# A change to a kernel

A Trainium2 kernel in raw Bass. Each change is traced through the code before it is run; then its result is given, and at the end why.

## The inputs

The reference program's inputs, by name, type and shape:

~~~text
L0_attn_a_x: float32 [2, 1024, 128]
L0_attn_a_W_qk: float32 [128, 2048]
L0_attn_a_W_out: float32 [1024, 128]
L0_attn_b_W_in: float32 [128, 512]
L0_attn_b_b_in: float32 [512]
L0_attn_b_conv_w: float32 [256, 3]
L0_attn_b_conv_b: float32 [256]
L0_attn_b_W_dt: float32 [256, 64]
L0_attn_b_b_dt: float32 [64]
L0_attn_b_W_B: float32 [256, 64]
L0_attn_b_b_B: float32 [64]
L0_attn_b_W_C: float32 [256, 64]
L0_attn_b_b_C: float32 [64]
L0_attn_b_W_si: float32 [64, 256]
L0_attn_b_b_si: float32 [256]
L0_attn_b_D: float32 [256]
L0_attn_b_W_out: float32 [256, 128]
L0_attn_b_b_out: float32 [128]
L0_ffn_gate_w: float32 [128, 16]
L0_ffn_gate_b: float32 [16]
L0_ffn_shared_wg: float32 [128, 64]
L0_ffn_shared_wu: float32 [128, 64]
L0_ffn_shared_wd: float32 [64, 128]
L0_ffn_experts_wg: float32 [16, 128, 64]
L0_ffn_experts_wu: float32 [16, 128, 64]
L0_ffn_experts_wd: float32 [16, 64, 128]
~~~

## The kernel

This version passes the check below. Parts that the changes do not touch are left out, as marked.

~~~python
from contextlib import ExitStack
import concourse.bass as bass
from concourse import mybir
FP32 = mybir.dt.float32
F32R = mybir.dt.float32r
BF16 = mybir.dt.bfloat16
I32 = mybir.dt.int32
ALU = mybir.AluOpType
ACT = mybir.ActivationFunctionType
AX = mybir.AxisListType
P = 128
BATCH, SEQ, D = 2, 1024, 128
TOKENS = BATCH * SEQ
TILES = TOKENS // P
BANK = 512
GROUPS = TOKENS // BANK
PER = BANK // P
# ... lines 18 to 25 left out
INNER, STATE, TAPS = 256, 64, 3
# ... lines 27 to 31 left out
class Scope:
# ... lines 33 to 39 left out
    def sb(self, name, shape, dt=FP32):
        return self.stack.enter_context(self.nc.sbuf_tensor(f"{self.tag}_{name}", shape, dt))
    def ps(self, name, n=1):
        banks = [self.stack.enter_context(self.nc.psum_tensor(f"{self.tag}_{name}{i}", [P, BANK], FP32))
                 for i in range(n)]
        return banks if n > 1 else banks[0]
    def sem(self, name):
        return self.stack.enter_context(self.nc.semaphore(f"{self.tag}_{name}"))
# ... lines 48 to 56 left out
def scale_rows(dve, out, x, moments, rstd, done):
    for t in range(x.shape[1]):
        last = dve.tensor_scalar(out[:, t, :], x[:, t, :], moments[:, t, 0:1], rstd[:, t:t + 1], ALU.subtract, ALU.mult)
    last.then_inc(done, 1)
def layernorm_transposed(nc, s, k, load, banks, xn, sync_first, vector_first, gpsimd_work):
# ... lines 62 to 75 left out
    def norm(eng, n):
        eng.wait_ge(inverted, n + 1)
        scale_rows(eng, grp(xn, n), grp(k.x, n), grp(moments, n), cols(rstd, n), normed)
# ... lines 79 to 83 left out
    def high_part(act, n):
        act.wait_ge(transposed, n + 1)
        act.activation(k.xhi[:, n * BANK:(n + 1) * BANK], tp[n % EARLY][:, :], ACT.Copy).then_inc(high, 1)
    def low_part(dve, n):
        dve.wait_ge(high, n + 1)
        c = slice(n * BANK, (n + 1) * BANK)
        dve.tensor_tensor(k.xlo[:, c], tp[n % EARLY][:, :], k.xhi[:, c].bitcast(FP32), ALU.subtract).then_inc(low, 1)
    with nc.Block() as block:
        @block.sync
        def _(sp):
# ... lines 94 to 96 left out
        def _(pool):
            gpsimd_work(pool)
        @block.vector
        def _(dve):
            count = [0]
            def statistics(n):
# ... lines 103 to 107 left out
            for n in range(EARLY):
                statistics(n)
            for n in range(EARLY):
                invert(n)
                norm(dve, n)
            for n in range(EARLY, GROUPS):
                statistics(n)
# ... lines 115 to 120 left out
        def _(act):
# ... lines 122 to 128 left out
        def _(pe):
# ... lines 130 to 136 left out
    return later(norm), later(turn), later(high_part), later(low_part), low
# ... lines 138 to 150 left out
BURST_OF = [max(r for r, b in enumerate(BURSTS) if any(s == slot for s, _ in b)) for slot in range(NSLOT)]
# ... lines 152 to 168 left out
def attention(nc, k, w_qk, load_x, load_w_out):
    uses = ring_uses()
    number = {use: i for i, use in enumerate(uses)}
    with Scope(nc, "at") as s:
# ... lines 173 to 175 left out
        probs = s.sb("probs", [P, 2, NSLOT * BANK])
        sums = k.x[:, :, :].rearrange("p t d -> p (t d)").rearrange("p (l q) -> p l q", l=2)
# ... lines 178 to 180 left out
        w_hi = [s.sb(f"w_hi{i}", [P, 2, P], F32R) for i in range(2)]
        w_lo = [s.sb(f"w_lo{i}", [P, 2, P], F32R) for i in range(2)]
        inv = [s.sb(f"inv{h}", [P, BANK]) for h in range(2)]
# ... lines 184 to 189 left out
        after_query = s.sb("after_query", [P, BANK])
        ring = [s.stack.enter_context(nc.psum_tensor(f"at_ring{i}", [P, 2, BANK], FP32)) for i in range(3)]
# ... lines 192 to 221 left out
        def at_slot(slot, seg=0):
            return slot * BANK + P * sum(b - a for _, a, b in SLOTS[slot][:seg])
# ... lines 224 to 232 left out
        def split_w(pool, p):
            pool.wait_ge(w_loaded, 16 * (p + 1))
            wait(pool, proj_ready, 4 * (p - 1))
            pool.tensor_copy(w_hi[p % 2][:, :, :], w_raw[:, :, :]).then_inc(w_split, 1)
            pool.wait_ge(w_split, 2 * p + 1)
            pool.tensor_tensor(w_lo[p % 2][:, :, :], w_raw[:, :, :], w_hi[p % 2][:, :, :].bitcast(FP32),
                               ALU.subtract).then_inc(w_split, 1)
        def set_up(pool):
# ... lines 241 to 246 left out
            pool.affine_select(out=after_query[:, BANK - P:BANK], in_=after_query[:, BANK - P:BANK], compare_op=ALU.is_ge,
# ... lines 248 to 265 left out
        with nc.Block() as block:
            @block.sync
            def _(sp):
# ... lines 269 to 274 left out
            def _(pool):
                def add_up(unit, n):
# ... lines 277 to 282 left out
                    def add(a, b, left, right):
                        return pool.tensor_tensor(sums[:, :, a * P:b * P], left, right, ALU.add)
                    def more(a, b, slot, seg):
                        return add(a, b, sums[:, :, a * P:b * P], part(slot, seg, a, b))
                    if n == 0:
                        done = add(1, 4, part(0, 0, 1, 4), part(1, 0, 1, 4))
                    elif n == 1:
                        done = pool.tensor_copy(sums[:, :, 0:P], part(0, 0, 0, 1))
# ... lines 291 to 294 left out
                    elif n == 4:
                        done = add(4, 8, part(3, 0, 4, 8), part(4, 0, 4, 8))
# ... lines 297 to 317 left out
            def _(act):
                def keys_high(unit):
# ... lines 320 to 323 left out
                    bank = pair("K", unit)[:, :, :].rearrange("p h c -> p (h c)")
                    act.activation(k_t, bank, ACT.Copy).then_inc(kt_done, 1)
                    act.activation(kh[unit % 2][:, :], bank, ACT.Copy).then_inc(hi_done, 1)
                def queries_high(unit):
                    act.wait_ge(proj_ready, 2 * unit + 2)
                    bank = pair("Q", unit)[:, :, :].rearrange("p h c -> p (h c)")
                    act.activation(qh[unit % 2][:, :], bank, ACT.Copy).then_inc(hi_done, 1)
# ... lines 331 to 343 left out
                def exponentials(unit, slot):
# ... lines 345 to 348 left out
                    act.activation(probs[:, :, slot * BANK:(slot + 1) * BANK], pair("S", unit, slot)[:, :, :], ACT.Exp,
# ... lines 350 to 374 left out
            def _(dve):
                def queries_low(unit):
                    dve.wait_ge(hi_done, 2 * unit + 2)
                    bank = pair("Q", unit)[:, :, :].rearrange("p h c -> p (h c)")
                    dve.tensor_tensor(ql[unit % 2][:, :], bank, qh[unit % 2][:, :].bitcast(FP32), ALU.subtract)\
                       .then_inc(q_low, 1)
                def maxima(unit, m):
                    dve.wait_ge(max_ready, 2 * (NMAX * unit + m) + 2)
                    for i, a, b, at in MAX_FILLS[m]:
# ... lines 384 to 387 left out
                        for l in range(2):
                            sums_ps = pair("M", unit, m)[:, l, at:at + w]
                            last = dve.tensor_tensor_reduce(
                                out=sums_ps, in0=sums_ps, in1=after_query[:, BANK - w:BANK],
                                scale=1.0, scalar=MASKED, op0=ALU.add, op1=ALU.max,
# ... lines 393 to 398 left out
                def max_rows(unit):
                    dve.wait_ge(rows_ps_ready, 2 * unit + 2)
                    dve.tensor_tensor(m_rows[unit % 2][:, :].rearrange("r (i q) -> r i q", i=QT),
                                      misc[:, 0:P].unsqueeze(1).to_broadcast([P, QT, P]), bcast(neg_pick[:, :], P), ALU.mult)\
                       .then_inc(rows_done, 1)
                def scale_out(g, half):
                    dve.wait_ge(inv_done, 2 * g + half + 1)
                    dve.wait_ge(av_done, 2 * (NBURST * g + (NBURST if half else 1)))
                    at = (g // BATCH) * TOKENS + (g % BATCH) * SEQ + half * BANK
                    dve.tensor_tensor(k.attn_t[:, at:at + BANK], out_ps[:, :], inv[half][:, :], ALU.mult)\
# ... lines 409 to 442 left out
            def _(pe):
                def project(unit, what):
# ... lines 445 to 447 left out
                    for half in range(2):
                        at = (unit % BATCH) * SEQ + half * BANK
                        c, out = slice(at, at + BANK), pair(what, unit)[:, half, :]
                        pe.matmul(out, w_hi[p % 2][:, a, :], k.xhi[:, c], start=True, stop=False)
                        pe.matmul(out, w_hi[p % 2][:, a, :], k.xlo[:, c], start=False, stop=False)
                        last = pe.matmul(out, w_lo[p % 2][:, a, :], k.xhi[:, c], start=False, stop=True)
# ... lines 454 to 478 left out
                def scores(unit, slot):
# ... lines 480 to 485 left out
                    for seg, (j, a, b) in enumerate(SLOTS[slot]):
                        q, keys, o = slice(a * P, b * P), slice(j * P, (j + 1) * P), at_slot(slot, seg) - slot * BANK
                        to = [out[:, l, o:o + (b - a) * P] for l in range(2)]
                        for l in range(2):
                            pe.matmul(to[l], kh[u][rows(l), keys], qh[u][rows(l), q], start=True, stop=False)
                        for l in range(2):
                            pe.matmul(to[l], kh[u][rows(l), keys], ql[u][rows(l), q], start=False, stop=False)
                        for l in range(2):
                            pe.matmul(to[l], kl[u][rows(l), keys], qh[u][rows(l), q], start=False, stop=False)
                        for h in range(2 if a == j else 0):
                            for l in range(2):
                                pe.matmul(to[l][:, 0:P], mask2[rows(l), h, :], eye2[rows(l), h, :], start=False, stop=False)
                        for l in range(2):
                            last = pe.matmul(to[l], ones_r[rows(l), :], m_rows[u][rows(l), q], start=False, stop=True)
                            if seg + 1 == len(SLOTS[slot]):
                                last.then_inc(scores_ready, 1)
                def outputs(g, r):
# ... lines 503 to 507 left out
                    pe.wait_ge(exp_done, NSLOT * g + max(slot for slot, _ in BURSTS[r]) + 1)
# ... lines 509 to 518 left out
                def denominators(g, half):
# ... lines 520 to 523 left out
                    for l in range(2):
                        pe.matmul(misc[rows(l), :], ones[:, :], sums[:, l, half * BANK:(half + 1) * BANK],
# ... lines 526 to 566 left out
PREPARE = dict(statistics=-21, root=-17, norm=-16, residual=-15, turn=-14, high=-13,
               low=-13, logits=-10, sigmoid=-9, natural=-8, route1=-8, route2=-7, route3=-6, turn_w=-5, w_high=-5)
FINISH = dict(add_up=0, statistics=2, root=4, norm=4, turn=6, high=7, low=7)
SOURCE_TILES = [[-23, -22.8, -22.6, -22.4], [-20, -19, -18, -13.5], [-13.4, -9, -7.9, -7.8], [-4.9, -4.8, -4.7, -4.6]]
SOURCE_ADDED = [-22, -12.5, -5.5, -1.3]
SECOND = dict(norm=-5.8, turn=-4.5)
ORDER = ["source", "add_up", "sigmoid"] + [p for p in PREPARE if p != "sigmoid"]
def agenda(pieces, with_finish, tiles=False):
    found = []
    for n in range(GROUPS):
        for piece in pieces:
            if piece == "source":
                found += [(at, piece, n, t) for t, at in enumerate(SOURCE_TILES[n])] if tiles else \
                    [(SOURCE_ADDED[n], piece, n, 0)]
            if piece in PREPARE:
                at = PREPARE[piece] + STEPS * n
                if piece == "root" and n == 1:
# ... lines 584 to 590 left out
class GroupNorm:
    def __init__(self, s, tag):
        self.xn = s.sb(f"{tag}_xn", [P, PER, D])
        self.stats, self.moments = s.sb(f"{tag}_stats", [P, PER, 6]), s.sb(f"{tag}_moments", [P, PER, 2])
        self.sd, self.rstd = [s.sb(f"{tag}_{n}", [P, PER]) for n in ("sd", "rstd")]
        self.small, self.varied, self.rooted, self.normed, self.turned, self.high, self.low = [
            s.sem(f"{tag}_{n}") for n in ("small", "varied", "rooted", "normed", "turned", "high", "low")]
    def statistics(self, dve, n, x):
        row_statistics(dve, self.stats, self.moments, x, self.small, 2 * n, self.varied)
    def norm(self, dve, n, x):
        dve.wait_ge(self.rooted, n + 1)
        dve.reciprocal(self.rstd[:, :], self.sd[:, :]).then_inc(self.small, 1)
        dve.wait_ge(self.small, 2 * n + 2)
        wait(dve, self.turned, n)
        scale_rows(dve, self.xn, x, self.moments, self.rstd, self.normed)
    def low_part(self, dve, n, lo, hi, bank):
        dve.wait_ge(self.high, n + 1)
        dve.tensor_tensor(lo, bank[:, :], hi.bitcast(FP32), ALU.subtract).then_inc(self.low, 1)
    def root(self, act, n, eps):
        act.wait_ge(self.varied, n + 1)
        act.activation(self.sd[:, :], self.moments[:, :, 1], ACT.Sqrt, bias=eps[:, :]).then_inc(self.rooted, 1)
    def high_part(self, act, n, hi, bank):
        act.wait_ge(self.turned, n + 1)
        act.activation(hi, bank[:, :], ACT.Copy).then_inc(self.high, 1)
    def turn(self, pe, n, bank, ident):
        pe.wait_ge(self.normed, n + 1)
        for t in range(PER):
            last = pe.transpose(bank[:, t * P:(t + 1) * P], self.xn[:, t, :], ident[:, :])
        last.then_inc(self.turned, 1)
def mixture(nc, tag, k, f, source, source_ready=None, load_x=None, weights=None, next_norm=False, store=None, ahead_of=None, first=None):
    with Scope(nc, tag) as s:
        g_ps, u_ps, acc, misc = s.ps("g", RING), s.ps("u", RING), s.ps("acc"), s.ps("misc", 2)
        src_ps = [g_ps[0], g_ps[1], u_ps[0], u_ps[1]]
        gate = [s.sb(f"gate{r}", [P, BANK]) for r in range(BUFS)]
        prod = [s.sb(f"prod{r}", [P, BANK]) for r in range(BUFS)]
        hid = [s.sb(f"hid{r}", [P, BANK]) for r in range(BUFS)]
        wb = [s.sb(f"wb{r}", [P, BANK]) for r in range(SPREAD)]
        wb_loaded = [s.sem(f"wb_loaded{r}") for r in range(SPREAD)]
        g_ready, u_ready = s.sem("g_ready"), s.sem("u_ready")
        gated, weighted = s.sem("gated"), s.sem("weighted")
        hid_ready, down_done, acc_used, stored = s.sem("hid_ready"), s.sem("down_done"), s.sem("acc_used"), s.sem("stored")
        x_loaded = [s.sem(f"x_loaded{n}") for n in range(GROUPS if load_x else 0)]
        sourced, added, summed = s.sem("sourced"), s.sem("added"), s.sem("summed")
        before, after = first or GroupNorm(s, "before"), GroupNorm(s, "after") if next_norm else None
        early = 1 if first else 0
        score_t = s.sb("score_t", [EXPERTS, BANK])
        full = [P, PER, EXPERTS]
        sc, w = s.sb("sc", full), s.sb("w", full)
        top, at_top = s.sb("top", [P, PER, 8]), s.sb("at_top", [P, PER, 8], mybir.dt.uint32)
        at_f, share = s.sb("at_f", [P, 2, PER]), s.sb("share", [P, 2, PER])
        picked, parts = s.sb("picked", [P, 2, PER, EXPERTS]), s.sb("parts", [P, 2, PER, EXPERTS])
        den, rec = s.sb("den", [P, PER]), s.sb("rec", [P, PER])
        logit_ready, scored, nat_ready, nat_read = [s.sem(n) for n in ("logit_ready", "scored", "nat_ready", "nat_read")]
        route_step, w_ready, wt_ready, wt_done, wt_stored = [
            s.sem(n) for n in ("route_step", "w_ready", "wt_ready", "wt_done", "wt_stored")]
        wt_far = nc.dram_tensor(f"{tag}_wt_far", [2, EXPERTS, BANK], FP32)
        if weights:
            raw = {n: s.sb(f"raw_{n}", [P, EXPERTS + 2, INTER]) for n in ("wg", "wu")}
            gate_raw = s.sb("gate_raw", [P, EXPERTS])
            iota_i = s.sb("iota_i", full, I32)
            loaded, split, padded, low_split, iota_made = [
                s.sem(n) for n in ("loaded", "split", "padded", "low_split", "iota_made")]
        def grp(t, n):
            return t[:, n * PER:(n + 1) * PER, :]
        def cols(n):
# ... lines 656 to 662 stand in the diff
                while todo and todo[0][0] <= g:
                    emit(*todo.pop(0)[1:])
                if g == -1:
                    step(None)
            step(NSTEPS)
            for item in todo:
                emit(*item[1:])
        with nc.Block() as block:
            @block.tensor
            def _(pe):
                def up(out, hi, lo, st, n):
                    wh = hi[:, 2 * st:2 * st + 2, :].rearrange("p e i -> p (e i)")
                    wl = lo[:, 2 * st:2 * st + 2, :].rearrange("p e i -> p (e i)")
                    pe.matmul(out[:, :], wh, k.xhi[:, cols(n)], start=True, stop=False)
                    pe.matmul(out[:, :], wh, k.xlo[:, cols(n)], start=False, stop=False)
                    return pe.matmul(out[:, :], wl, k.xhi[:, cols(n)], start=False, stop=True)
                def down(g):
                    n, st = divmod(g, STEPS)
                    pe.wait_ge(hid_ready, g + 1)
                    if st == 0:
                        wait(pe, acc_used, n)
                    for t in range(PER):
                        last = pe.matmul(acc[:, t * P:(t + 1) * P], hid[g % BUFS][:, t * P:(t + 1) * P],
                                         f.wd[:, st, :], start=(st == 0 and t == 0), stop=(st == LAST),
                                         skip_group_check=True)
                    last.then_inc(down_done, 1)
                def step(g):
                    if g is None:
                        pe.wait_ge(added, 3 - early)
                        if weights:
                            pe.wait_ge(low_split, 3)
# ... lines 694 to 701 left out
                    if g == 1:
                        pe.wait_ge(added, GROUPS - early)
# ... lines 704 to 707 left out
                    if g == 0:
                        emit("logits", 1, "first")
                    if g > 1:
                        down(g - 2)
                def emit(piece, n, kind):
                    if piece == "source":
                        if source_ready and n == 0 and kind == 0:
                            source_ready(pe)
                        last = source(pe, n * PER + kind, src_ps[n][:, kind * P:(kind + 1) * P])
# ... lines 717 to 728 left out
                    elif piece == "logits" and (n != 1 or kind == "first"):
# ... lines 730 to 734 left out
                        pe.matmul(o, f.gate_hi[:, :], k.xhi[:, cols(n)], start=True, stop=False)
                        pe.matmul(o, f.gate_hi[:, :], k.xlo[:, cols(n)], start=False, stop=False)
                        pe.matmul(o, f.gate_lo[:, :], k.xhi[:, cols(n)], start=False, stop=True)\
# ... lines 738 to 751 left out
                interleave(("source", "turn", "logits", "natural", "turn_w"), emit, step, tiles=True)
            @block.scalar
            def _(act):
                def step(g):
                    if g is None or g == NSTEPS:
# ... lines 757 to 760 left out
                def emit(piece, n, kind):
                    norm = before if kind == "prepare" else after
                    if piece == "root":
                        norm.root(act, n, k.eps)
                        if ahead_of and n == 1 and norm is after:
                            ahead_of.split_high(act)
                        if n == 0 and norm is before:
                            act.preload_act_table_set("sigmoid_and_others")
                    elif piece == "high":
                        norm.high_part(act, n, k.xhi[:, cols(n)], misc[0])
                        if weights and n == 0 and norm is before:
# ... lines 772 to 776 left out
                        if n == 1 and norm is before:
# ... lines 778 to 787 left out
                interleave(("root", "high", "sigmoid", "w_high"), emit, step)
            @block.vector
            def _(dve):
# ... lines 791 to 795 left out
                def step(g):
                    if g is None or g == NSTEPS:
# ... lines 798 to 807 left out
                    dve.tensor_tensor(hid[r][:, :], left[:, :], u_ps[g % RING][:, :], ALU.mult).then_inc(hid_ready, 1)
                def emit(piece, n, kind):
                    norm = before if kind == "prepare" else after
                    if piece == "source":
                        dve.wait_ge(sourced, n + 1 - early)
                        if load_x:
                            dve.wait_ge(x_loaded[n], 16)
                        dve.tensor_tensor(grp(k.x, n), grp(k.x, n),
                                          src_ps[n][:, :].rearrange("p (t d) -> p t d", t=PER), ALU.add)\
                           .then_inc(added, 1)
                    elif piece == "statistics":
                        if norm is before:
                            dve.wait_ge(added, n + 1 - early)
                        else:
                            dve.wait_ge(acc_used, n + 1)
                        norm.statistics(dve, n, grp(k.x, n))
                    elif piece == "norm":
                        if norm is before:
                            wait(dve, summed, n)
                        norm.norm(dve, n, grp(k.x, n))
                        if ahead_of and n == 1 and norm is after:
                            ahead_of.split_low(dve)
                    elif piece == "low":
                        norm.low_part(dve, n, k.xlo[:, cols(n)], k.xhi[:, cols(n)], misc[0])
                        if weights and n == 0 and norm is before:
# ... lines 833 to 835 left out
                    elif piece == "route1":
# ... lines 837 to 846 left out
                        dve.tensor_tensor(den[:, :], top[:, :, 0], top[:, :, 1], ALU.add)
# ... lines 848 to 850 left out
                    elif piece == "route2":
                        dve.tensor_copy(at_f[:, :, :], at_top[:, :, 0:2].rearrange("p t r -> p r t"))
                        then(dve.reciprocal(rec[:, :], den[:, :]))
                        dve.tensor_tensor(share[:, :, :], top[:, :, 0:2].rearrange("p t r -> p r t"),
                                          rec[:, :].unsqueeze(1).to_broadcast([P, 2, PER]), ALU.mult)
                        then(dve.tensor_tensor(picked[:, :, :, :], f.iota[:, :, :].unsqueeze(1).to_broadcast([P, 2, PER, EXPERTS]),
                                               at_f[:, :, :].unsqueeze(3).to_broadcast([P, 2, PER, EXPERTS]), ALU.is_equal))
                    elif piece == "route3":
                        then(dve.tensor_tensor(parts[:, :, :, :], picked[:, :, :, :],
                                               share[:, :, :].unsqueeze(3).to_broadcast([P, 2, PER, EXPERTS]), ALU.mult))
                        wait(dve, wt_ready, n)
                        dve.tensor_tensor(w[:, :, :], parts[:, 0, :, :], parts[:, 1, :, :], ALU.add).then_inc(w_ready, 1)
# ... lines 863 to 867 left out
                    elif piece == "add_up":
                        dve.wait_ge(down_done, STEPS * (n + 1))
                        dve.wait_ge(summed, n + 1)
                        dve.tensor_tensor(grp(k.x, n), grp(k.xr, n),
                                          acc[:, :].rearrange("p (t d) -> p t d", t=PER), ALU.add).then_inc(acc_used, 1)
                interleave(("source", "statistics", "norm", "low", "route1", "route2", "route3", "add_up"),
                           emit, step)
            @block.gpsimd
            def _(pool):
# ... lines 877 to 884 left out
                def step(g):
                    if g is None or g == NSTEPS:
                        return
                    n, st = divmod(g, STEPS)
                    if st < LAST:
# ... lines 890 to 893 left out
                        pool.tensor_tensor(prod[g % BUFS][:, :], gate[g % BUFS][:, :], wb[q % SPREAD][:, :], ALU.mult)\
                            .then_inc(weighted, 1)
                def emit(piece, n, kind):
# ... lines 897 to 900 left out
                    pool.tensor_tensor(grp(k.xr, n), grp(k.x, n), before.xn[:, :, :], ALU.add).then_inc(summed, 1)
                interleave(("residual",), emit, step)
            if True:
                @block.sync
                def _(sp):
# ... lines 906 to 927 left out
                    for n in range(GROUPS + 1):
# ... lines 929 to 934 left out
                        if n and store is not None:
# ... lines 936 to 939 left out
                    if store is not None:
                        sp.wait_ge(stored, 16 * GROUPS)
class StateSpaceWeights:
    def __init__(self, s, ins):
        KT = INNER // P
        self.ins, self.loaded, self.w_in_loaded = ins, s.sem("ssm_loaded"), s.sem("ssm_w_in_loaded")
        self.scaled, self.split = s.sem("ssm_scaled"), s.sem("ssm_split")
        self.w_main, self.tap_row = s.sb("w_main", [P, INNER]), s.sb("tap_row", [P, INNER, TAPS])
        self.b_row, self.edge = s.sb("b_row", [2, INNER]), s.sb("edge", [2, INNER])
        wide = [P, TAPS + 1, INNER]
        self.w_raw, self.w_hi, self.w_lo = s.sb("w_raw", wide), s.sb("w_hi", wide, F32R), s.sb("w_lo", wide, F32R)
        self.b_in = s.sb("b_in", [P, 2 * KT])
        self.conv_w, self.conv_b, self.skip = s.sb("conv_w", [P, KT, TAPS]), s.sb("conv_b", [P, KT]), s.sb("skip", [P, KT])
# ... lines 953 to 958 left out
    def load(self, sp):
# ... lines 960 to 967 left out
        sp.dma_start(self.w_raw[:, TAPS, :], ins["W_in"][:, INNER:2 * INNER]).then_inc(self.w_in_loaded, 16)
        sp.dma_start(self.tap_row[:, :, :].rearrange("p c t -> p (c t)"),
                     ins["conv_w"].rearrange("c t -> (c t)").partition_broadcast(P)).then_inc(self.w_in_loaded, 16)
        dma(self.b_row[:, :], ins["b_in"][0:INNER].partition_broadcast(2))
        dma(self.b_in[:, :], col(ins["b_in"]))
        dma(self.conv_w[:, :, :], ins["conv_w"].rearrange("(c p) t -> p c t", p=P))
        dma(self.conv_b[:, :], col(ins["conv_b"]))
        dma(self.skip[:, :], col(ins["D"]))
        for n in ("dt", "B", "C"):
            dma(self.w_s[n][:, :, :], ins[f"W_{n}"].rearrange("(c p) n -> p c n", p=P))
            for b in range(BATCH):
                dma(self.b_s[n][b * STATE:(b + 1) * STATE, :], ins[f"b_{n}"].rearrange("(p a) -> p a", a=1))
        for b in range(BATCH):
            dma(self.w_si[b * STATE:(b + 1) * STATE, :], ins["W_si"])
        dma(self.b_si[:, :], col(ins["b_si"]))
        dma(self.w_out[:, :, :], ins["W_out"].rearrange("(c p) n -> p c n", p=P))
        dma(self.b_out[:, :], ins["b_out"].partition_broadcast(P))
        sp.wait_ge(self.loaded, self.count)
    def scale_taps(self, pool):
        pool.wait_ge(self.w_in_loaded, 16 * 3)
        for t in range(TAPS):
            pool.tensor_tensor(self.w_raw[:, t, :], self.w_main[:, :], self.tap_row[:, :, t], ALU.mult)\
                .then_inc(self.scaled, 1)
    def split_high(self, act):
        act.wait_ge(self.scaled, TAPS)
        act.activation(self.w_hi[:, :, :], self.w_raw[:, :, :], ACT.Copy).then_inc(self.split, 1)
    def split_low(self, dve):
        dve.wait_ge(self.split, 1)
        dve.tensor_tensor(self.w_lo[:, :, :], self.w_raw[:, :, :], self.w_hi[:, :, :].bitcast(FP32), ALU.subtract)
SETS = BATCH * (INNER // P)
SSM_USES = [("main", i) for i in range(SETS)] + [("gate", 0), ("gate", 1)] + \
# ... lines 999 to 1004 stand in the diff
    with Scope(nc, "ss") as s:
        ring, st_ps, turn_ps = s.ps("ring", SSM_BANKS), s.ps("st", 3), s.ps("turn")
        w_s, b_s, w_si, b_si, b_out = v.w_s, v.b_s, v.w_si, v.b_si, v.b_out
        used = [0]
        def room(n):
            used[0] += n
            return k.attn_t[:, used[0] - n:used[0]]
        sg = [room(TOKENS) for _ in range(KT)]
        xs = [room(TOKENS) for _ in range(KT)]
        sig = [room(BANK) for _ in range(2)]
        dt_t, decay, drive, state, y = [s.sb(n, [P, SEQ]) for n in ("dt_t", "decay", "drive", "state", "y")]
        rows = PER * BATCH
        y_c = s.sb("y_c", [P, 2, rows, STATE])
        yt = s.sb("yt", [P, SEQ])
        stats, moments = s.sb("stats", [P, 2, rows, 6]), s.sb("moments", [P, 2, rows, 2])
        sd, rstd = [s.sb(n, [P, 2, rows]) for n in ("sd", "rstd")]
        late = GroupNorm(s, "late")
        main_ready, main_sig, xs_done = s.sem("main_ready"), s.sem("main_sig"), s.sem("xs_done")
        gate_ready, gate_done = s.sem("gate_ready"), s.sem("gate_done")
        link, edged, summed_up = s.sem("link"), s.sem("edged"), s.sem("summed_up")
        ssm_ready, dt_done, skipped = s.sem("ssm_ready"), s.sem("dt_done"), s.sem("skipped")
        y_done, nat_ready = s.sem("y_done"), s.sem("nat_ready")
        varied, rooted, normed, yt_ready, yt_done = [
            s.sem(n) for n in ("varied", "rooted", "normed", "yt_ready", "yt_done")]
        out_ready, closed = s.sem("out_ready"), s.sem("closed")
        first_z, sourced, biased, added = s.sem("first_z"), s.sem("sourced"), s.sem("biased"), s.sem("added")
        number = {use: i for i, use in enumerate(SSM_USES)}
        def bank(what, i):
            if (what, i) not in number:
                return st_ps[1 + i - SETS]
            return ring[number[(what, i)] % SSM_BANKS]
        def bank_free(pe, what, i):
            if (what, i) not in number:
                pe.wait_ge(y_done, 2)
                return
            at = number[(what, i)] - SSM_BANKS
            if at >= 0:
                before, j = SSM_USES[at]
                pe.wait_ge({"main": xs_done, "gate": gate_done, "out": closed}[before], j + 1)
        def tile(i):
            h, j = divmod(i, SETS)
            return h, j // KT, j % KT
        def out_tile(i):
            h, j = divmod(i, SETS)
            return h, j % BATCH, j // BATCH
        def tokens(b, h):
            return slice(b * SEQ + h * BANK, b * SEQ + (h + 1) * BANK)
        def half(h):
            return slice(h * BANK, (h + 1) * BANK)
        first_x = k.x[:, 0:PER, :]
        last_x = k.x[:, LATE * PER:(LATE + 1) * PER, :]
        last_cols = slice(LATE * BANK, (LATE + 1) * BANK)
        with nc.Block() as block:
            @block.gpsimd
            def _(pool):
                pool.wait_ge(v.loaded, v.count)
                pool.wait_ge(late.normed, 1)
                each = b_out[:, :].unsqueeze(1).to_broadcast([P, TILES, D])
                pool.tensor_tensor(k.x[:, :, :], k.x[:, :, :], each, ALU.add).then_inc(biased, 1)
                for i in range(2 * SETS):
                    h, b, c = tile(i)
# ... lines 1066 to 1074 stand in the diff
            def _(pe):
                def main(i):
                    h, b, c = tile(i)
                    bank_free(pe, "main", i)
                    out = bank("main", i)
                    if b * 2 + h == LATE:
                        pe.wait_ge(late.low, 1)
                    for t in reversed(range(TAPS)):
                        back = TAPS - 1 - t
                        skip = 2 if h == 0 and back else 0
                        at = b * SEQ + h * BANK
                        o, r = out[:, skip:BANK], slice(at + skip - back, at + BANK - back)
                        hi, lo = [w[:, t, c * P:(c + 1) * P] for w in (v.w_hi, v.w_lo)]
                        pe.matmul(o, hi, k.xhi[:, r], start=(back == 0), stop=False, skip_group_check=True)
                        pe.matmul(o, hi, k.xlo[:, r], start=False, stop=False, skip_group_check=True)
                        last = pe.matmul(o, lo, k.xhi[:, r], start=False, stop=(t == 0), skip_group_check=True)
                    if i == 0:
                        pe.wait_ge(edged, 2)
                    if h == 0:
                        for part in (k.xhi, k.xlo):
                            pe.matmul(out[:, 1:2], v.w_raw[:, 1, c * P:(c + 1) * P], part[:, b * SEQ:b * SEQ + 1].bitcast(FP32),
                                      start=False, stop=False, skip_group_check=True)
                        last = pe.matmul(out[:, 0:2], v.edge[:, c * P:(c + 1) * P], k.ident[0:2, 0:2], start=False, stop=True,
                                         skip_group_check=True)
                    last.then_inc(main_ready, 1)
                def gate(i):
                    h, b, c = tile(i)
                    bank_free(pe, "gate", i)
                    out, r = bank("gate", i)[:, :], tokens(b, h)
                    hi, lo = [w[:, TAPS, c * P:(c + 1) * P] for w in (v.w_hi, v.w_lo)]
                    pe.matmul(out, hi, k.xhi[:, r], start=True, stop=False)
                    pe.matmul(out, hi, k.xlo[:, r], start=False, stop=False)
                    pe.matmul(out, lo, k.xhi[:, r], start=False, stop=True).then_inc(gate_ready, 1)
                def states(h):
                    if h:
                        pe.wait_ge(y_done, h)
                    for q, name in enumerate(("dt", "B", "C")):
                        for b in range(BATCH):
                            if q == 0:
                                pe.wait_ge(xs_done, SETS * h + KT * (b + 1))
                            for c in range(KT):
                                last = pe.matmul(st_ps[q][b * STATE:(b + 1) * STATE, :], w_s[name][:, c, :],
                                                 xs[c][:, tokens(b, h)], start=(c == 0), stop=(c == KT - 1))
                        last.then_inc(ssm_ready, 1)
                def turn_y(h):
                    pe.wait_ge(y_done, h + 1)
                    if h:
                        pe.wait_ge(yt_done, h)
                    else:
                        pe.wait_ge(late.low, 1)
                    for t in range(PER):
                        at = (h * PER + t) * P
                        last = pe.transpose(turn_ps[:, t * P:(t + 1) * P], y[:, at:at + P], k.ident[:, :])
                    last.then_inc(nat_ready, 1)
                def turn_back(h):
                    pe.wait_ge(normed, h + 1)
                    for t in range(PER):
                        last = pe.transpose(turn_ps[:, t * P:(t + 1) * P],
                                            y_c[:, h, 2 * t:2 * t + 2, :].rearrange("p b s -> p (b s)"), k.ident[:, :])
                    last.then_inc(yt_ready, 1)
                def outputs(half_of):
                    pe.wait_ge(yt_done, half_of + 1)
                    for i in range(SETS * half_of, SETS * (half_of + 1)):
                        h, b, c = out_tile(i)
                        bank_free(pe, "out", i)
# ... lines 1140 to 1145 stand in the diff
                    for t in range(PER):
                        last = source(pe, t, st_ps[0][:, t * P:(t + 1) * P])
                    last.then_inc(sourced, 1)
                main(0)
                main(1)
                late.turn(pe, 0, turn_ps, k.ident)
                main(2)
                main(3)
                gate(0)
                gate(1)
                states(0)
                main(4)
                turn_y(0)
                main(5)
                main(6)
                turn_back(0)
                main(7)
                outputs(0)
                states(1)
                first_source()
                turn_y(1)
                for i in range(2, 2 * SETS - 1):
                    gate(i)
# ... lines 1169 to 1174 stand in the diff
                    _, _, c = tile(i)
                    act.wait_ge(main_ready, i + 1)
                    if i == 0:
                        act.wait_ge(summed_up, 4)
                    wait(act, xs_done, i - 1)
                    act.activation(sig[i % 2], bank("main", i)[:, :], ACT.Sigmoid, bias=v.bias[:, c:c + 1])\
                       .then_inc(main_sig, 1)
                def use_gate(i):
                    h, b, c = tile(i)
                    act.wait_ge(gate_ready, i + 1)
                    act.activation(sg[c][:, tokens(b, h)], bank("gate", i)[:, :], ACT.Sigmoid,
                                   bias=v.b_in[:, KT + c:KT + c + 1]).then_inc(gate_done, 1)
                def steps(h):
                    act.wait_ge(ssm_ready, 3 * h + 1)
                    act.activation(dt_t[:, half(h)], st_ps[0][:, :], ACT.Sigmoid, bias=b_s["dt"][:, :])\
                       .then_inc(dt_done, 1)
                def root(h):
                    act.preload_act_table_set("sqrt_and_others")
                    act.wait_ge(varied, h + 1)
                    act.activation(sd[:, h, :], moments[:, h, :, 1], ACT.Sqrt, bias=k.eps[:, :]).then_inc(rooted, 1)
                    act.preload_act_table_set("sigmoid_and_others")
                def copy(h):
                    act.wait_ge(yt_ready, h + 1)
                    act.activation(yt[:, half(h)], turn_ps[:, :], ACT.Copy).then_inc(yt_done, 1)
                act.preload_act_table_set("sqrt_and_others")
                late.root(act, 0, k.eps)
                act.preload_act_table_set("sigmoid_and_others")
                act.wait_ge(v.loaded, v.count)
                use_main(0)
                use_main(1)
                late.high_part(act, 0, k.xhi[:, last_cols], turn_ps)
# ... lines 1206 to 1211 left out
                root(0)
# ... lines 1213 to 1217 left out
                root(1)
# ... lines 1219 to 1221 left out
                for i in range(SETS, 2 * SETS):
                    use_gate(i)
                act.preload_act_table_set("sqrt_and_others")
                first.root(act, 0, k.eps)
                act.preload_act_table_set("sigmoid_and_others")
            @block.vector
            def _(dve):
# ... lines 1229 to 1233 left out
                def edges():
                    taps = v.tap_row[0:2, :, :]
                    dve.scalar_tensor_tensor(out=v.edge[:, :], in0=taps[:, :, 1], scalar=k.ident[0:2, 0:1],
                                             in1=taps[:, :, 0], op0=ALU.mult, op1=ALU.add).then_inc(edged, 1)
                    dve.wait_ge(edged, 1)
                    dve.scalar_tensor_tensor(out=v.edge[:, :], in0=v.edge[:, :], scalar=-1.0, in1=v.b_row[:, :],
                                             op0=ALU.mult, op1=ALU.mult).then_inc(edged, 1)
                def biases():
                    w = v.conv_w
                    dve.tensor_tensor(v.bias[:, :], w[:, :, 0], w[:, :, 1], ALU.add).then_inc(summed_up, 1)
                    dve.wait_ge(summed_up, 1)
                    dve.tensor_tensor(v.bias[:, :], v.bias[:, :], w[:, :, 2], ALU.add).then_inc(summed_up, 1)
                    dve.wait_ge(summed_up, 2)
                    dve.tensor_tensor(v.bias[:, :], v.bias[:, :], v.b_in[:, 0:KT], ALU.mult).then_inc(summed_up, 1)
                    dve.wait_ge(summed_up, 3)
                    dve.tensor_tensor(v.bias[:, :], v.bias[:, :], v.conv_b[:, :], ALU.add).then_inc(summed_up, 1)
                    dve.wait_ge(summed_up, 4)
                def silu(i):
                    h, b, c = tile(i)
                    dve.wait_ge(main_sig, i + 1)
                    dve.scalar_tensor_tensor(out=xs[c][:, tokens(b, h)], in0=bank("main", i)[:, :], scalar=v.bias[:, c:c + 1],
                                             in1=sig[i % 2], op0=ALU.add, op1=ALU.mult).then_inc(xs_done, 1)
                def scan(h):
                    r = half(h)
                    dve.wait_ge(dt_done, h + 1)
                    dve.tensor_scalar(decay[:, r], dt_t[:, r], -1.0, 1.0, ALU.mult, ALU.add)
                    dve.wait_ge(ssm_ready, 3 * h + 2)
                    then(dve.scalar_tensor_tensor(out=drive[:, r], in0=st_ps[1][:, :], scalar=b_s["B"][:, :],
                                                  in1=dt_t[:, r], op0=ALU.add, op1=ALU.mult))
                    first = 0.0 if h == 0 else state[:, BANK - 1:BANK]
                    then(dve.tensor_tensor_scan(state[:, r], decay[:, r], drive[:, r], first, ALU.mult, ALU.add))
                    dve.wait_ge(ssm_ready, 3 * h + 3)
                    dve.scalar_tensor_tensor(out=y[:, r], in0=st_ps[2][:, :], scalar=b_s["C"][:, :],
                                             in1=state[:, r], op0=ALU.add, op1=ALU.mult).then_inc(y_done, 1)
                natural = turn_ps[:, :].rearrange("p (t s) -> p t s", s=STATE)
                def statistics(h):
                    dve.wait_ge(nat_ready, h + 1)
                    count[0] = row_statistics(dve, stats[:, h, :, :], moments[:, h, :, :], natural, link, count[0], varied)
                def norm(h):
                    dve.wait_ge(varied, h + 1)
                    then(dve.tensor_tensor(y_c[:, h, :, :], natural, bcast(moments[:, h, :, 0], STATE), ALU.subtract))
                    dve.wait_ge(rooted, h + 1)
# ... lines 1276 to 1293 stand in the diff
                biases()
                late.norm(dve, 0, last_x)
                silu(0)
                silu(1)
                late.low_part(dve, 0, k.xlo[:, last_cols], k.xhi[:, last_cols], turn_ps)
                silu(2)
                silu(3)
                scan(0)
                statistics(0)
                silu(4)
                norm(0)
                silu(5)
                silu(6)
                silu(7)
                for i in range(SETS):
                    add_out(i)
                for i in (0, 2):
                    multiply(i, KT).then_inc(first_z, 1)
                scan(1)
                statistics(1)
                norm(1)
                dve.wait_ge(sourced, 1)
                dve.wait_ge(biased, 1)
                dve.tensor_tensor(first_x, first_x, st_ps[0][:, :].rearrange("p (t d) -> p t d", t=PER), ALU.add)\
# ... lines 1318 to 1328 stand in the diff
    x_view = ins["attn_a_x"].rearrange("b (t p) d -> p (b t) d", p=P)
    out_view = out.rearrange("b (t p) d -> p (b t) d", p=P)
    def pick(prefix):
        return {n[len(prefix):]: a for n, a in ins.items() if n.startswith(prefix)}
    with Scope(nc, "all") as s:
        k = Box()
        k.x = s.sb("x", [P, TILES, D])
        k.xhi = s.sb("xhi", [P, TOKENS], F32R)
        k.xlo = s.sb("xlo", [P, TOKENS], F32R)
        k.ident = s.sb("ident", [P, P])
        k.eps = s.sb("eps", [P, 1])
        k.ident_made = ident_made = s.sem("ident_made")
        with nc.Block() as block:
            @block.gpsimd
            def _(pool):
                pool.memset(k.eps[:, :], EPS).then_inc(ident_made, 1)
                pool.memset(k.ident[:, :], 0.0).then_inc(ident_made, 1)
                pool.wait_ge(ident_made, 2)
                pool.affine_select(out=k.ident[:, :], in_=k.ident[:, :], compare_op=ALU.not_equal, fill=1.0,
                                   base=0, pattern=[[-1, P]], channel_multiplier=1)
        def load_x(sp, sems):
            for n in range(GROUPS):
                sp.dma_start(k.x[:, n * PER:(n + 1) * PER, :], x_view[:, n * PER:(n + 1) * PER, :])\
                  .then_inc(sems[n], 16)
        with Scope(nc, "a1") as a1:
            k.attn_t = a1.sb("attn_t", [P, PAIRS * BATCH * SEQ])
            k.room = a1.sb("room", [P, PAIRS * D])
            w_out_loaded = a1.sem("w_out_loaded")
            def load_w_out(sp):
                sp.dma_start(k.room[:, :].rearrange("r (p n) -> r p n", p=PAIRS),
                             ins["attn_a_W_out"].rearrange("(p r) n -> r p n", r=P)).then_inc(w_out_loaded, 16)
# ... lines 1360 to 1362 left out
def rest(nc, k, r, ins, pick, load_x, w_out_loaded, out_view):
    KT = INNER // P
# ... lines 1365 to 1372 left out
    f.wt = r.sb("wt", [EXPERTS, BANK])
# ... lines 1374 to 1384 left out
    with Scope(nc, "m2w") as w:
# ... lines 1386 to 1391 left out
        first = GroupNorm(w, "first")
        state_space(nc, k, ssm, z, ssm_out, first)
        mixture(nc, "m2", k, f, ssm_out, store=out_view, first=first)
# ... lines 1395 to 1409 left out
~~~

## The check

Each version is built for the chip and then run in the instruction-level simulator with its race detector on. The run must end, and the outputs must be finite and agree with the reference within bounds. A version can fail by a data race, a semaphore race, a deadlock, NaN or inf, wrong values, a read of memory that it has not written, or a refusal by the build. The simulator fills memory that was never written with NaN and refuses most reads of bytes that still belong to an earlier tile.

## Change 1, to the kernel above

~~~diff
--- before.py
+++ after.py
@@ -656,7 +656,7 @@
             return slice(n * BANK, (n + 1) * BANK)
         def interleave(pieces, emit, step, tiles=False):
             todo = [item for item in agenda(pieces, next_norm, tiles)
-                    if item[2] >= early or item[1] not in ("source", "statistics", "root", "norm")]
+                    if item[2] >= early or item[1] not in ("source", "statistics", "root")]
             for g in range(-1, NSTEPS):
                 if g >= 0:
                     step(g)
@@ -999,6 +999,7 @@
     [("main", SETS + i) for i in range(SETS)] + [("out", i) for i in range(SETS)] + \
     [("gate", i) for i in range(2, 2 * SETS)] + [("out", SETS + i) for i in range(2, SETS)]
 SSM_BANKS = 4
+WARM = 13
 def state_space(nc, k, v, z, source, first):
     KT = INNER // P
     LATE = GROUPS - 1
@@ -1066,9 +1067,9 @@
                     pool.wait_ge(xs_done, i + 1)
                     pool.tensor_scalar(z[c][:, tokens(b, h)], xs[c][:, tokens(b, h)], v.skip[:, c:c + 1],
                                        b_si[:, c:c + 1], ALU.mult, ALU.add).then_inc(skipped, 1)
-                for i in (1, 3, SETS, SETS + 2):
+                for i, n in ((1, 2), (3, 4), (SETS, SETS + 1), (SETS + 2, SETS + 2)):
                     h, b, c = out_tile(i)
-                    pool.wait_ge(closed, i + 1)
+                    pool.wait_ge(closed, n)
                     pool.wait_ge(gate_done, SETS * (h + 1))
                     pool.tensor_tensor(z[c][:, tokens(b, h)], z[c][:, tokens(b, h)], sg[c][:, tokens(b, h)], ALU.mult)
             @block.tensor
@@ -1140,6 +1141,9 @@
                         r = slice(b * STATE, (b + 1) * STATE)
                         pe.matmul(bank("out", i)[:, :], w_si[r, c * P:(c + 1) * P], yt[r, half(h)],
                                   start=True, stop=True).then_inc(out_ready, 1)
+                def busy(n):
+                    for _ in range(n):
+                        pe.matmul(turn_ps[:, :], v.w_hi[:, TAPS, 0:P], k.xhi[:, 0:BANK], start=True, stop=True)
                 def first_source():
                     pe.wait_ge(first_z, KT)
                     pe.wait_ge(dt_done, 2)
@@ -1169,6 +1173,7 @@
                 turn_back(1)
                 gate(2 * SETS - 1)
                 outputs(1)
+                busy(WARM)
             @block.scalar
             def _(act):
                 def use_main(i):
@@ -1276,18 +1281,19 @@
                     then(dve.reciprocal(rstd[:, h, :], sd[:, h, :]))
                     dve.tensor_tensor(y_c[:, h, :, :], y_c[:, h, :, :], bcast(rstd[:, h, :], STATE), ALU.mult)\
                        .then_inc(normed, 1)
-                def add_out(i):
+                def add_out(i, to=None):
                     h, b, c = out_tile(i)
                     r = tokens(b, h)
                     dve.wait_ge(out_ready, i + 1)
                     dve.wait_ge(skipped, SETS * (h + 1))
-                    dve.tensor_tensor(z[c][:, r], z[c][:, r], bank("out", i)[:, :], ALU.add).then_inc(closed, 1)
-                def multiply(i, gates):
+                    dve.tensor_tensor(z[c][:, r] if to is None else to, z[c][:, r], bank("out", i)[:, :], ALU.add)\
+                       .then_inc(closed, 1)
+                def multiply(i, gates, added_up=None, sums=0):
                     h, b, c = out_tile(i)
                     r = tokens(b, h)
-                    dve.wait_ge(closed, i + 1)
+                    dve.wait_ge(closed, sums or i + 1)
                     dve.wait_ge(gate_done, gates)
-                    return dve.tensor_tensor(z[c][:, r], z[c][:, r], sg[c][:, r], ALU.mult)
+                    return dve.tensor_tensor(z[c][:, r], z[c][:, r] if added_up is None else added_up, sg[c][:, r], ALU.mult)
                 late.statistics(dve, 0, last_x)
                 dve.wait_ge(v.loaded, v.count)
                 edges()
@@ -1318,11 +1324,12 @@
                    .then_inc(added, 1)
                 dve.wait_ge(added, 1)
                 first.statistics(dve, 0, first_x)
-                for i in range(SETS, 2 * SETS):
+                for i in (SETS, SETS + 2):
                     add_out(i)
                 for i in (SETS + 1, SETS + 3):
-                    multiply(i, 2 * SETS)
-                first.norm(dve, 0, first_x)
+                    add_out(i, bank("out", i)[:, :])
+                for i in (SETS + 1, SETS + 3):
+                    multiply(i, 2 * SETS, bank("out", i)[:, :], 2 * SETS)
 class Box:
     pass
 def hybrid_block_kernel(nc, ins, out):
~~~

### Trace

1. Hunks in order.
 - `interleave` no longer drops `norm` with `n < early`, which touches `first.xn`, `first.rstd` and the semaphores `small`, `normed`.
 - `WARM = 13` is a new constant.
 - The pool loop over `z` waits on `closed` with new counts.
 - `busy(n)` adds matmuls into `turn_ps` that read `v.w_hi` and `k.xhi`, called after `outputs(1)`.
 - `add_out` gets a target `to`, and `multiply` gets a source `added_up` and a count `sums`.
 - The DVE tail issues `add_out` as 4, 6, 5, 7, with 5 and 7 writing their PSUM bank, then `multiply` 5 and 7. `first.norm` leaves `state_space`.

2. Hunk 1: is `norm` for n = 0 now done exactly once? `state_space` drops `first.norm(dve, 0, first_x)`. With `first` given, `early` is 1. The item ("norm", 0) passes the new filter, because its name is no longer in the excluded tuple. The m2 call gives no `next_norm`, so `after` is None and `before` is `first`. Only the DVE list names "norm". It is done once, by `norm.norm(dve, n, grp(k.x, n))`, and `grp(k.x, 0)` is the same `k.x[:, 0:PER, :]` as `first_x`.

3. Its waits. `wait(dve, summed, 0)` asks for zero. `dve.wait_ge(self.rooted, 1)` is met by `first.root(act, 0, k.eps)`, which remains in `state_space` and waits on `varied` from `first.statistics(dve, 0, first_x)`, also kept. The reciprocal raises `small`, and the wait is for 2. Statistics for n = 0 ran with base 0, and n = 1 uses base `2 * n` = 2, so the count follows the same pattern as n = 0 in a mixture without `first`. `turned` is asked for 0. `first` belongs to scope `w`, which encloses both calls, so its tiles survive.

4. Could statistics for n = 1 overwrite the single `moments` tile before norm 0 reads it? Norm 0 sits at -16. Statistics 1 sits at -21 + STEPS. The line setting STEPS is left out. `SOURCE_ADDED[1]` is -12.5, and statistics 1 on DVE waits `added` for n = 1, an increment made by DVE itself. That statistics must therefore come after -12.5 in the agenda, or the DVE queue would wait on itself even in the passing kernel. So norm 0 at -16 precedes it on DVE. Between them, statistics 1 writes `moments` after norm 0 has been issued on the same engine. Norms 0 and 1 in an `early = 0` mixture have that relation too, but that alone does not close it. What bears on it is `row_statistics(..., self.small, 2 * n, ...)`, whose body is left out. The printed engine order has the reads issued first, with the intervening source addition and its `added` wait between them.

5. Consumers of `first.xn`. PE `turn` waits `normed, 1` and reads `xn`. The pool residual reads `before.xn`; lines 897 to 900, where its wait would stand, are left out. PE's turn is explicit. Nothing printed between the blocks reads `xn`, and `k.x` group 0 is next overwritten by `add_up`, which waits `down_done` and `summed`, both downstream of norm 0. DVE does not block PE: norm 0 depends only on semaphores already raised in `state_space` and on `small` from its own reciprocal.

6. `busy(13)`: is `turn_ps` free? Its readers are ACT `copy(0)` and `copy(1)`, DVE `statistics` and `norm` for both halves, and the late group's high and low parts. `outputs(1)` begins with `pe.wait_ge(yt_done, 2)`, which `copy(1)` raises on its read of `turn_ps`. `turn_back(1)` waited `normed, 2`, raised by the last op of `norm(1)`. `turn_y(0)` waited `late.low, 1`. All readers are finished before the first busy matmul, and no later reader is printed.

7. Operands of `busy`: `v.w_hi[:, TAPS, 0:P]` is [128, 128] F32R, `k.xhi[:, 0:BANK]` is [128, 512] F32R, and the output is 512 fp32, one bank. Each has `start=True, stop=True`, so no open group is disturbed; `turn_ps` is a bank of its own. `gate(0)` reads the same weights and the same columns (tokens(0, 0) is 0 to 512), so the bytes are written. The only printed writer of `k.xhi` in this block is `last_cols`, columns 1536 to 2048.

8. Busy matmuls raise no semaphore. Does the next block's use of PSUM race with them? Other passing code ends a block this way: `affine_select` on `k.ident` has no increment and its result is read by other engines later, so the block's end must order unfinished compute work. Also PE MATMULs complete in program order by the Trainium skill's TensorE page, and mixture's readers of PSUM wait on later PE increments.

9. Pool counts. SETS is 2 × 256/128 = 4. `closed` is raised by add_out 0, 1, 2, 3 (1 to 4), then 4, 6, 5, 7 (5 to 8).
 - (1, 2): tile 1 is closed at 2.
 - (3, 4): tile 3 is closed at 4.
 - (4, 5): tile 4 is closed at 5.
 - (6, 6): tile 6 is closed at 6.
 Each count is met only after the wanted tile, since one engine makes all increments in order. `gate_done` is waited to 4, then 8. Pool writes tiles 4 and 6 (b = 0) and DVE writes 5 and 7 (b = 1), which are disjoint columns of `z`.

10. Who else counts `closed`? `bank_free` does, with `j + 1`. From `SSM_USES`: out 0 to 3 are uses 10 to 13, gates 2 to 7 are 14 to 19, out 6 and 7 are 20 and 21. Uses 14 to 17 follow out 0 to 3 and wait `closed` 1 to 4, in unchanged order. Uses 20 and 21 follow gates 4 and 5 and wait `gate_done` 5 and 6. Nothing reuses the bank of out 4 to 7, so the reordering breaks no reuse.

11. add_out 5: in0 is `z` in SBUF, in1 and out are `bank("out", 5)` = `st_ps[2]`. One PSUM tensor input and an fp32 PSUM write are legal on VectorE, and the in-place addresses coincide element by element. It waits `out_ready` 6; add_out 6 already waited 7. add_out 7 uses use 21, `ring[1]`, after `out_ready` 8. PE then writes only `turn_ps`; ACT may still read gates 6 and 7 in `ring[2]` and `ring[3]`. No bank is shared. `y_done` 2 freed `st_ps[2]` beforehand.

12. multiply 5 and 7: `dve.wait_ge(closed, 8)` covers both PSUM sums, a completed-write wait for the same-engine read. `gate_done` is 8. Result is (z + bank) × sg into `z`, with one PSUM input: the old value. For multiply 0 and 2, `sums or i + 1` gives 1 and 3, as before.

13. Progress: no new wait depends on something behind it. PE's `outputs(1)` never needs `closed` above 4, and pool's last needs 6, which DVE raises without pool. No cycle appears.

14. Weighing: no fault was found. The riskiest new access is the PSUM write of add_out 5 and 7 read back by `multiply`, closed by `dve.wait_ge(closed, sums or i + 1)` with 8. Left-out lines (the residual's wait, `row_statistics`) leave a small doubt. The forecast is a pass.

Verdict before the run: it passes the check (chance of passing: 88 in 100).

### Result

The version passed the check. It also gave the right result on a Trainium2 chip.

## Why change 1 passed

A near version failed with a data race:

~~~text
RaceCondition: Single-core race (core 0)
READ(ss_st2) without proper synchronization with prior op WRITE(ss_st2) which is DVE instruction #1026, but this READ is only synchronized with DVE instructions through #1025.
Prior Instruction I-8760 : DVE TensorTensor wait:S[ss_skipped]>=8 out=[dt.float32@ss_st2_set:[[512, 128], [1, 512]]] in=[dt.float32@m2w_z0_set+1536:[[2048, 128], [1, 512]], dt.float32@ss_st2_set:[[512, 128], [1, 512]]] op=AluOpType.add  update:S[ss_closed]++1
[cut]
~~~

From that version to this one:

~~~diff
--- before.py
+++ after.py
@@ -1289,8 +1289,8 @@
                     dve.tensor_tensor(z[c][:, r] if to is None else to, z[c][:, r], bank("out", i)[:, :], ALU.add)\
                        .then_inc(closed, 1)
-                def multiply(i, gates, added_up=None):
+                def multiply(i, gates, added_up=None, sums=0):
                     h, b, c = out_tile(i)
                     r = tokens(b, h)
-                    dve.wait_ge(closed, i + 1)
+                    dve.wait_ge(closed, sums or i + 1)
                     dve.wait_ge(gate_done, gates)
                     return dve.tensor_tensor(z[c][:, r], z[c][:, r] if added_up is None else added_up, sg[c][:, r], ALU.mult)
@@ -1330,5 +1330,5 @@
                     add_out(i, bank("out", i)[:, :])
                 for i in (SETS + 1, SETS + 3):
-                    multiply(i, 2 * SETS, bank("out", i)[:, :])
+                    multiply(i, 2 * SETS, bank("out", i)[:, :], 2 * SETS)
 class Box:
     pass
~~~

The place most likely to break is a PSUM value written and read back by the same engine. `add_out(i, bank("out", i)[:, :])` leaves its sum in the bank, and `multiply` takes it as `added_up`. The VectorE skill page states that program order alone does not make a same-engine read-after-write safe, and the race detector, as its message shows, asks for proper synchronization with the write, here given by a semaphore wait that covers it.

The DVE tail issues `add_out` for tiles 4, 6, 5, 7, raising `closed` to 5, 6, 7, 8. `multiply` for tile 5 must therefore wait for at least 7. `dve.wait_ge(closed, sums or i + 1)` with `2 * SETS` = 8 covers both sums.

The near version waited `i + 1`: 6 for tile 5, which tile 6's sum already meets. Its message fits. The prior write is a DVE add into `ss_st2`, which is `bank("out", 5)` = `st_ps[1 + 5 - 4]`, with `m2w_z0` at +1536, the columns of tile 5 (b = 1, h = 1, c = 0). The read is ordered only through #1025, one short of #1026; #1025 is likely tile 6's add. The message is cut before the reader, but the only printed instruction that reads this bank after tile 5's add is `multiply` for tile 5, and its wait is the only one whose count the repair changes. Tile 7's own `i + 1` is 8 and was already enough.

This version passed on a chip; the near version on a chip is not run.

The trace in hindsight. The forecast was right. No step's conclusion proves false. One clause of step 13 is too strong: DVE does not raise `closed` to 6 without pool, because `add_out` waits for `skipped` at 8, which pool raises; there is still no cycle, since pool raises it ahead of its loop over `z`. Step 12 decided it: 8 on `closed` covers both PSUM sums before `multiply` reads them. Step 9 supplies the count, since 4, 6, 5, 7 raise `closed` to 5 through 8; the trace did not go on to say that `i + 1` = 6 would miss tile 5, which is what the near version's race shows.

Step 4 rested on the left-out body of `row_statistics` (it got round the left-out value of STEPS by the wait on `added`), step 5 on the left-out wait of the residual, and step 8 on an inference about the block's end. The pass settles these doubts for the run made; it does not print the lines.

To carry over. When a change reorders the instructions that raise a counting semaphore, recount each wait that used an index plus one against the new issue order, including waits on the same VectorE queue where one instruction reads what an earlier one wrote.
